# A change to a kernel

A Trainium2 kernel in Tile for eight cores. Each change is traced through the code before it is run; then its result is given, and at the end why.

## The inputs

From the reference program:

~~~python
kernel_name = 'mk_flamingo_gated_d1_seqx_r4_0bcec6'
~~~

The reference program's inputs, by name, type and shape, before any split over the cores:

~~~text
x: bfloat16 [2, 512, 1024]
ctx_4096: bfloat16 [2, 1024, 1024]
g_xattn: bfloat16 [1]
g_ffn: bfloat16 [1]
L0_xattn_x1_scale: bfloat16 [1]
L0_xattn_x1_zp: bfloat16 [1]
L0_xattn_x2_scale: bfloat16 [1]
L0_xattn_x2_zp: bfloat16 [1]
L0_ffn_W_base: bfloat16 [1024, 1024]
L0_ffn_b_base: bfloat16 [1024]
L0_ffn_W_gate: bfloat16 [8, 1024]
L0_ffn_W_thr: bfloat16 [1024]
L0_ffn_b_thr: bfloat16 [1]
L0_ffn_A_w: bfloat16 [8, 16, 1024]
L0_ffn_B_w: bfloat16 [8, 1024, 16]
~~~

## The kernel

This version passes the check below.

~~~python
from contextlib import ExitStack
import concourse.bass as bass
import concourse.tile as tile
from concourse import mybir
from concourse.masks import make_identity
from concourse.libnrt import (PhysicalAddress, logical_to_physical_core_id, get_dma_mask_from_physical)
F32 = mybir.dt.float32
BF = mybir.dt.bfloat16
U8 = mybir.dt.uint8
ALU = mybir.AluOpType
ACT = mybir.ActivationFunctionType
AX = mybir.AxisListType
ENG = mybir.EngineType
POOL = ENG.Pool
def input_shard_spec():
    return {
        "x": ("core_a", ("core_b", "hbm"), None),
        "ctx_4096": ("core_a", None, "hbm"),
        "L0_ffn_W_base": (("hbm", "core_b"), None),
        "L0_ffn_b_base": ("hbm",),
        "L0_ffn_B_w": (None, "hbm", None),
    }
def peers(arm):
    base = arm.logical - arm.logical % 8
    return arm.logical % 8, [PhysicalAddress.from_phys(logical_to_physical_core_id(base + r, arm.node_id_4))
                             for r in range(8)]
def kernel(tc, ins, outs):
    nc = tc.nc
    V, S, G, T = nc.vector, nc.scalar, nc.gpsimd, nc.tensor
    x, ctx = ins["x"], ins["ctx_4096"]
    W, b = ins["L0_ffn_W_base"], ins["L0_ffn_b_base"]
    Wg, Wt = ins["L0_ffn_W_gate"], ins["L0_ffn_W_thr"]
    A, B = ins["L0_ffn_A_w"], ins["L0_ffn_B_w"]
    out = outs[0]
    D = 1024
    with (
        tc.tile_pool(name="sb", bufs=1) as sb,
        tc.tile_pool(name="ps", bufs=2, space=bass.MemoryType.PSUM) as ps,
        tc.tile_pool(name="pa", bufs=1, space=bass.MemoryType.PSUM) as pa,
    ):
        manual = ExitStack()
        manual.enter_context(tc.manual_schedule(engines={ENG.PE, ENG.DVE, ENG.Activation, ENG.Pool, ENG.SP}))
        def sbt(shape, name, dt=BF):
            return sb.tile(shape, dt, name=name)
        xt = sbt([128, D], "xt")
        scal = sbt([128, 7], "scal")
        ctxt = sbt([128, 8, 512], "ctxt")
        def ld_scal(q, i):
            n = ["L0_xattn_x2_scale", "L0_xattn_x2_zp", "L0_xattn_x1_scale", "L0_xattn_x1_zp",
                 "g_xattn", "g_ffn", "L0_ffn_b_thr"][i]
            q.dma_start(out=scal[:, i:i + 1], in_=ins[n][:].unsqueeze(0).to_broadcast([128, 1]))
        def ld_ctx(k):
            nc.sync.dma_start(out=ctxt[:, 2 * k:2 * k + 2, :],
                              in_=ctx[0, k * 256:(k + 1) * 256, :].rearrange("(c p) d -> p c d", p=128))
        for h in range(2):
            nc.sync.dma_start(out=xt[:, h * 512:(h + 1) * 512], in_=x[0, :, h * 512:(h + 1) * 512])
        ld_ctx(0)
        ld_scal(nc.sync, 2)
        ld_scal(nc.sync, 3)
        for k in range(1, 4):
            ld_ctx(k)
        half = sbt([128, 1], "half", F32)
        V.memset(half[:], -0.5)
        dummy = sbt([128, 1], "dummy", F32)
        S.activation(out=dummy[:], in_=half[:], func=ACT.Tanh)
        apid = nc.scalar.partition_id()
        At = sbt([128, D], "At")
        for h, off in enumerate([(apid % 2) * 512, 512 - (apid % 2) * 512]):
            nc.scalar.dma_start(out=At[:, h * 512:(h + 1) * 512],
                                in_=A[:, :, bass.ds(off, 512)].rearrange("e r d -> (e r) d"))
        pid = nc.sync.partition_id()
        offs = [(pid % 2) * 512, 512 - (pid % 2) * 512]
        Gt = sbt([9, D], "Gt")
        Wn = [sbt([128, 2, 512], f"Wn{h}") for h in range(2)]
        Bt = sbt([128, 8, 64], "Bt")
        row = sbt([2, 512], "row")
        def ld_w(h):
            nc.sync.dma_start(out=Wn[h][:], in_=W[:, bass.ds(offs[h], 512)].rearrange("(c p) d -> p c d", p=128))
        ld_w(0)
        for h in range(2):
            sl, src = slice(h * 512, (h + 1) * 512), bass.ds(offs[h], 512)
            nc.sync.dma_start(out=Gt[0:8, sl], in_=Wg[:, src])
            nc.sync.dma_start(out=Gt[8:9, sl], in_=Wt[src].unsqueeze(0))
        xo = [sbt([128, 512], f"xo{s}") for s in range(2)]
        q1T = [sbt([128, 8, 128], f"q1T{s}") for s in range(2)]
        x1 = [[sbt([128, 4, 128], f"x1_{s}{h}") for h in range(2)] for s in range(2)]
        ev = [[sbt([128, 8, 256], f"ev{s}{f}") for f in range(2)] for s in range(2)]
        WT = [[sbt([128, 4, 256], f"WT{f}{h}") for h in range(2)] for f in range(2)]
        wsb = [sbt([128, 2], f"wsb{f}") for f in range(2)]
        shared = [*WT[0], *WT[1], *wsb, xo[0], xo[1], q1T[1], x1[0][1], x1[1][1], *ev[0], *ev[1]]
        ones = sbt([128, 128], "ones")
        V.memset(ones[:], 1.0)
        zrow = sbt([128, 512], "zrow")
        V.memset(zrow[:], 0.0)
        floor = sbt([128, 9], "floor", F32)
        V.memset(floor[:], 0.0)
        V.memset(floor[:, 8:9], 1e-30)
        vv = [sbt([128, 18], f"vv{s}", F32) for s in range(2)]
        for v in vv:
            V.memset(v[:, 8:9], 0.0)
        AT = sbt([128, 8, 138], "AT")
        V.memset(AT[:, :, 137:138], 1.0 / D)
        onesD = sbt([128, 128], "onesD")
        V.memset(onesD[:], 1.0 / D)
        for i in (0, 1, 4):
            ld_scal(nc.gpsimd, i)
        ident = sbt([128, 128], "ident")
        make_identity(nc, ident[:])
        for i in (5, 6):
            ld_scal(nc.gpsimd, i)
        def bank(name):
            return pa.tile([128, 512], F32, name=name)
        def bank16(name, pool=pa):
            return pool.tile([128, 8, 128], BF, name=name)
        wb = bank("B1")
        def warm(n):
            for _ in range(n):
                T.matmul(wb[:], ones[:], zrow[:], start=True, stop=True)
        with tc.collective(replica_groups=[list(range(8))], shared_outs=[t[:] for t in shared], sems=25) as cc:
            sems = list(cc.sems)
            sx, sq, s10, s11, sw0, sw1, sws = sems[0:7]
            done, done_out = sems[23:25]
            def send(pp, me, dst, out_ap, in_ap, sem, local=None):
                cc.remote_dma(out_ap, in_ap, remote_sem=sem, pid=pp[dst].pnc, routing_id=pp[dst].rid,
                              local_sem=local or done,
                              dma_engine_mask=get_dma_mask_from_physical(pp[me].phys, pp[dst].phys))
            def swap(out_ap, in_ap, sem):
                for arm in tc.SwitchCoreId([POOL], n=512):
                    me, pp = peers(arm)
                    send(pp, me, me ^ 1, out_ap, in_ap, sem)
                cc.wait_inc(sem, 16, acquire=[out_ap])
            sc = sbt([128, 16], "sc", F32)
            u1 = sbt([128, D], "u1", U8)
            q1 = sbt([128, D], "q1")
            u2 = sbt([128, 8, 512], "u2", U8)
            q2 = sbt([128, 8, 512], "q2")
            st = sbt([128, 2, 6], "st", F32)
            mv = sbt([128, 8], "mv", F32)
            def p1(e, k, n=1):
                o, i = u2[:, k:k + n, :], ctxt[:, k:k + n, :]
                if e is S:
                    e.activation(out=o, in_=i, func=ACT.Identity, scale=sc[:, 7:8], bias=sc[:, 1:2])
                else:
                    e.tensor_scalar(out=o, in0=i, scalar1=sc[:, 7:8], scalar2=sc[:, 1:2], op0=ALU.mult, op1=ALU.add)
            def p2(e, k, n=1):
                o, i = q2[:, k:k + n, :], u2[:, k:k + n, :]
                if e is S:
                    e.activation(out=o, in_=i, func=ACT.Identity, bias=sc[:, 13:14])
                elif e is G:
                    e.tensor_scalar(out=o, in0=i, scalar1=1.0, scalar2=sc[:, 13:14], op0=ALU.mult, op1=ALU.add)
                else:
                    e.tensor_scalar(out=o, in0=i, scalar1=sc[:, 1:2], scalar2=None, op0=ALU.subtract)
            warm(15)
            for h in range(2):
                V.bn_stats(out=st[:, h, :], in_=xt[:, h * 512:(h + 1) * 512])
            V.bn_aggr(out=mv[:, 0:2], in_=st[:].rearrange("p a b -> p (a b)"))
            V.tensor_scalar_add(out=mv[:, 2:3], in0=mv[:, 1:2], scalar1=1e-5)
            G.tensor_tensor(out=mv[:, 3:4], in0=mv[:, 2:3], in1=half[:], op=ALU.pow)
            V.tensor_copy(out=sc[:, 0:2], in_=scal[:, 0:2])
            V.reciprocal(out=sc[:, 7:8], in_=sc[:, 0:1])
            V.tensor_copy(out=sc[:, 2:4], in_=scal[:, 2:4])
            V.tensor_scalar(out=sc[:, 13:14], in0=sc[:, 1:2], scalar1=-1.0, scalar2=None, op0=ALU.mult)
            V.reciprocal(out=sc[:, 4:5], in_=sc[:, 2:3])
            S.activation(out=sc[:, 9:10], in_=scal[:, 4:5], func=ACT.Tanh)
            p1(S, 0)
            p1(G, 1)
            p2(G, 1)
            V.tensor_tensor(out=mv[:, 4:5], in0=mv[:, 3:4], in1=sc[:, 4:5], op=ALU.mult)
            V.scalar_tensor_tensor(out=mv[:, 6:7], in0=mv[:, 0:1], scalar=mv[:, 4:5], in1=sc[:, 3:4],
                                   op0=ALU.mult, op1=ALU.subtract, reverse1=True)
            V.scalar_tensor_tensor(out=sc[:, 11:12], in0=sc[:, 2:3], scalar=sc[:, 0:1], in1=sc[:, 9:10],
                                   op0=ALU.mult, op1=ALU.mult)
            V.tensor_scalar(out=u1[:, 0:512], in0=xt[:, 0:512], scalar1=mv[:, 4:5], scalar2=mv[:, 6:7],
                            op0=ALU.mult, op1=ALU.add)
            S.activation(out=u1[:, 512:], in_=xt[:, 512:], func=ACT.Identity, scale=mv[:, 4:5], bias=mv[:, 6:7])
            p2(S, 0)
            for arm in tc.SwitchCoreId([POOL], n=512):
                me, pp = peers(arm)
                h = me % 2
                send(pp, me, me ^ 1, xo[1][:], xt[:, (1 - h) * 512:(2 - h) * 512], sx)
                send(pp, me, me, xo[0][:], xt[:, h * 512:(h + 1) * 512], sx)
            cc.wait_inc(sx, 32, acquire=[xo[0][:], xo[1][:]])
            p1(G, 2)
            p1(S, 4, 2)
            P = [[bank(f"{n}{i}") for i in range(2)] for n in "AB"]
            begun = {}
            def mm1(s, k, last=False):
                for m in range(4):
                    l = xo[s][:, m * 128:(m + 1) * 128] if k is None else q2[:, k, m * 128:(m + 1) * 128]
                    r = ident[:] if k is None else q1T[s][:, k, :]
                    T.matmul(P[s][m // 2][:, (m % 2) * 128:(m % 2 + 1) * 128], l, r, start=(s, m // 2) not in begun,
                             stop=last, skip_group_check=True)
                    begun[s, m // 2] = True
            def put_x1(s):
                own, sq_ = [t[:].rearrange("p a b -> p (a b)") for t in (x1[s][0], sqv[s][0])]
                V.tensor_copy(out=own[:, 0:256], in_=P[s][0][:, 0:256])
                S.activation(out=own[:, 256:], in_=P[s][1][:, 0:256], func=ACT.Copy)
                V.tensor_tensor(out=sq_[:, 0:256], in0=own[:, 0:256], in1=own[:, 0:256], op=ALU.mult)
                S.activation(out=sq_[:, 256:], in_=P[s][1][:, 0:256], func=ACT.Square)
            def tps(t, src, n):
                for j in range(8):
                    T.transpose(t[:, j, 0:n], src[:, j * 128:(j + 1) * 128], ident[0:n, 0:n])
            tq = []
            for h in range(2):
                sl = slice(h * 512, (h + 1) * 512)
                V.tensor_scalar(out=q1[:, sl], in0=u1[:, sl], scalar1=sc[:, 3:4], scalar2=sc[:, 11:12],
                                op0=ALU.subtract, op1=ALU.mult)
                t = bank16("tp", ps)
                tq.append(t)
                for j in range(4):
                    T.transpose(t[:, j, :], q1[:, (4 * h + j) * 128:(4 * h + j + 1) * 128], ident[:])
            tA = bank16("HG0")
            tps(tA, At, 128)
            for h in range(2):
                V.tensor_copy(out=q1T[0][:, 4 * h:4 * h + 4, :], in_=tq[h][:, 0:4, :])
            swap(q1T[1][:], q1T[0][:], sq)
            G.memset(Wn[1][0:1, 0, 0:1], 0.0)
            G.memset(Bt[0:1, 0, 0:1], 0.0)
            ld_w(1)
            nc.sync.dma_start(out=Bt[:], in_=B[:, :, :].rearrange("e (p c) r -> p e (c r)", c=4))
            nc.sync.dma_start(out=row[1:2, :], in_=b[:].unsqueeze(0))
            p1(S, 6)
            p2(S, 6)
            p1(G, 3)
            p2(G, 3)
            p2(V, 2)
            p1(V, 7)
            p2(V, 4)
            p2(V, 5)
            p2(V, 7)
            S.activation(out=AT[:, :, 0:128], in_=tA[:], func=ACT.Copy)
            WM = [sbt([128, 4, 256], f"WM{h}") for h in range(2)]
            wsp = [sbt([128, 2], f"wsp{h}", F32) for h in range(2)]
            wsm = sbt([128, 2], "wsm")
            junk = sbt([128, 512], "junk")
            def share(outs_, in_ap, sem):
                for arm in tc.SwitchCoreId([POOL], n=512):
                    me, pp = peers(arm)
                    o = outs_[(me // 2) % 2]
                    cc.remote_dma_fused([bass.RemoteDMATransfer(
                        dma_engine_mask=0xffff, srcs=[in_ap],
                        dsts=[bass.Dst(o, rid=pp[r].rid, pnc=pp[r].pnc, write_sem=sem.sem) for r in (me, me ^ 2)])],
                        local_sem=done)
                cc.wait_inc(sem, 32, acquire=list(outs_))
            def w_weights(h):
                w_transposes(h)
                share([WT[0][h][:], WT[1][h][:]], WM[h][:], [sw0, sw1][h])
            def w_transposes(h):
                t = ps.tile([128, 4, 2, 128], BF, name="tp")
                for kk in range(4):
                    for c in range(2):
                        T.transpose(t[:, kk, c, :], Wn[h][:, c, kk * 128:(kk + 1) * 128], ident[:])
                S.activation(out=WM[h][:].rearrange("p a b -> p (a b)"), in_=t[:].rearrange("p a b c -> p (a b c)"),
                             func=ACT.Copy)
            sqv = [[sbt([128, 4, 128], f"sqv{s}{h}") for h in range(2)] for s in range(2)]
            Bc = sbt([128, 4, 8, 16], "Bc")
            for k in (1, 0, 2, None):
                mm1(0, k)
            w_weights(0)
            for k in (4, 6, 5, 7):
                mm1(0, k)
            mm1(0, 3, last=True)
            tG = bank16("HG1")
            tps(tG, Gt, 9)
            put_x1(0)
            V.tensor_copy(out=AT[:, :, 128:136], in_=tG[:, :, 0:8])
            V.tensor_scalar(out=AT[:, :, 136:137], in0=tG[:, :, 8:9], scalar1=0.5, scalar2=None, op0=ALU.mult)
            swap(x1[1][1][:], x1[0][0][:], s11)
            ts1 = sbt([128, 4, 138], "ts1")
            ts2 = sbt([128, 2, 138], "ts2")
            G.tensor_copy(out=Bc[:], in_=Bt[:].rearrange("p e (c r) -> p c e r", c=4))
            G.tensor_tensor(out=ts1[:], in0=AT[:, 0:4, :], in1=AT[:, 4:8, :], op=ALU.add)
            G.tensor_tensor(out=ts2[:], in0=ts1[:, 0:2, :], in1=ts1[:, 2:4, :], op=ALU.add)
            for k in (None, 0, 1, 2, 3, 4, 5, 6):
                mm1(1, k)
            mm1(1, 7, last=True)
            S.activation(out=sc[:, 10:11], in_=scal[:, 5:6], func=ACT.Tanh)
            for c in range(2):
                S.activation(out=junk[:], in_=Wn[0][:, c, :], func=ACT.Copy, accum_out=wsp[0][:, c:c + 1])
            V.tensor_scalar(out=sc[:, 12:13], in0=scal[:, 6:7], scalar1=0.5, scalar2=None, op0=ALU.mult)
            V.reduce_sum(out=wsp[1][:], in_=Wn[1][:], axis=AX.X)
            V.tensor_add(out=wsm[:], in0=wsp[0][:], in1=wsp[1][:])
            V.tensor_tensor(out=sqv[1][1][:], in0=x1[1][1][:], in1=x1[1][1][:], op=ALU.mult)
            put_x1(1)
            swap(x1[0][1][:], x1[1][0][:], s10)
            share([wsb[0][:], wsb[1][:]], wsm[:], sws)
            HG = [None, None]
            def hg(s, h, first):
                if first:
                    HG[s] = bank(f"HG{s}")
                for k in range(4 * h, 4 * h + 4):
                    T.matmul(HG[s][:, 0:138], x1[s][h][:, k % 4, :], AT[:, k, :], start=(first and k % 4 == 0),
                             stop=(not first and k % 4 == 3), skip_group_check=True)
            def sumsq(s):
                for k in range(8):
                    T.matmul(HG[s][:, 138:139], sqv[s][k // 4][:, k % 4, :], onesD[:, 0:1], start=False,
                             stop=(k == 7), skip_group_check=True)
            Y = [bank("B0"), bank("A0")]
            def yw(s, f, lo=0, hi=8):
                for k in range(lo, hi):
                    T.matmul(Y[s][:, f * 256:(f + 1) * 256], x1[s][k // 4][:, k % 4, :], WT[f][k // 4][:, k % 4, :],
                             start=(k == 0 and f == 0), stop=False, skip_group_check=True)
            R = [sbt([128, 512], f"R{s}") for s in range(2)]
            def resid(s):
                t = bank16(["HG1", "A1"][s])
                for m in range(4):
                    T.transpose(t[:, m, :], x1[s][0][:, m, :], ident[:])
                return t[:, 0:4, :].rearrange("p m d -> p (m d)")
            gv = [sbt([128, 16], f"gv{s}", F32) for s in range(2)]
            diag = [sbt([128, 128], f"diag{s}") for s in range(2)]
            hc = [sbt([128, 138], f"hc{s}", F32) for s in range(2)]
            hw = [sbt([128, 128], f"hw{s}") for s in range(2)]
            hwT = [sbt([128, 128], f"hwT{s}") for s in range(2)]
            ms = [sbt([128, 2], f"ms{s}") for s in range(2)]
            msT = [sbt([2, 128], f"msT{s}") for s in range(2)]
            def stats(s):
                g, H = gv[s], HG[s]
                yield V.tensor_scalar(out=g[:, 0:1], in0=H[:, 137:138], scalar1=-1.0, scalar2=None, op0=ALU.mult)
                yield V.scalar_tensor_tensor(out=g[:, 2:3], in0=g[:, 0:1], scalar=g[:, 0:1], in1=H[:, 138:139],
                                             op0=ALU.mult, op1=ALU.subtract, reverse1=True)
                yield V.tensor_scalar(out=g[:, 2:3], in0=g[:, 2:3], scalar1=0.0, scalar2=1e-5, op0=ALU.max, op1=ALU.add)
                G.tensor_tensor(out=g[:, 3:4], in0=g[:, 2:3], in1=half[:], op=ALU.pow)
                yield V.scalar_tensor_tensor(out=hc[s][:], in0=sA[:], scalar=g[:, 0:1], in1=H[:, 0:138],
                                             op0=ALU.mult, op1=ALU.add)
                yield V.reduce_max(out=g[:, 4:5], in_=hc[s][:, 128:136], axis=AX.X)
                yield V.tensor_scalar(out=hc[s][:, 128:136], in0=hc[s][:, 128:136], scalar1=g[:, 4:5], scalar2=None,
                                      op0=ALU.subtract)
                yield V.tensor_copy(out=ms[s][:, 0:1], in_=g[:, 0:1])
            def gate(s):
                g, v = gv[s], vv[s]
                S.activation(out=g[:, 7:8], in_=hc[s][:, 136:137], func=ACT.Tanh, scale=g[:, 3:4], bias=sc[:, 12:13])
                S.activation(out=v[:, 0:8], in_=hc[s][:, 128:136], func=ACT.Exp, scale=g[:, 3:4],
                             accum_out=g[:, 6:7])
                yield V.tensor_tensor(out=ms[s][:, 1:2], in0=g[:, 2:3], in1=g[:, 3:4], op=ALU.mult)
                yield V.tensor_tensor(out=g[:, 12:13], in0=sc[:, 10:11], in1=g[:, 3:4], op=ALU.mult)
                yield V.tensor_scalar(out=g[:, 7:8], in0=g[:, 7:8], scalar1=0.0625, scalar2=0.0625,
                                      op0=ALU.mult, op1=ALU.add)
                yield V.tensor_tensor(out=g[:, 7:8], in0=g[:, 7:8], in1=g[:, 6:7], op=ALU.mult)
                yield V.scalar_tensor_tensor(out=v[:, 9:18], in0=v[:, 0:9], scalar=g[:, 7:8], in1=floor[:],
                                             op0=ALU.subtract, op1=ALU.max, accum_out=g[:, 8:9])
                yield V.reciprocal(out=g[:, 9:10], in_=g[:, 8:9])
                yield V.tensor_tensor(out=hw[s][:].rearrange("p (e r) -> p e r", e=8),
                                      in0=hc[s][:, 0:128].rearrange("p (e r) -> p e r", e=8),
                                      in1=v[:, 9:17].unsqueeze(2).to_broadcast([128, 8, 16]), op=ALU.mult)
                yield V.tensor_scalar(out=diag[s][:], in0=ident[:], scalar1=g[:, 9:10], scalar2=None, op0=ALU.mult)
            def run(*gens):
                gens = list(gens)
                while gens:
                    for one in list(gens):
                        if next(one, None) is None:
                            gens.remove(one)
            def ms_rows(s):
                t = bank16("A1")
                T.transpose(t[0:2, 0, :], ms[s][:], ident[:])
                S.activation(out=msT[s][:], in_=t[0:2, 0, :], func=ACT.Copy)
            def hw_rows(s):
                t = ps.tile([128, 512], F32, name="tp")
                T.matmul(t[:, 0:128], hw[s][:], diag[s][:], start=True, stop=True)
                V.tensor_copy(out=hwT[s][:], in_=t[:, 0:128])
            BT = sbt([128, 128, 4], "BT")
            BTf = BT[:].rearrange("p o c -> p (o c)")
            def low_rank(s, f):
                sl = slice(f * 256, (f + 1) * 256)
                T.matmul(Y[s][:, sl], msT[s][:], row[:, sl], start=False, stop=False, skip_group_check=True)
                T.matmul(Y[s][:, sl], hwT[s][:], BTf[:, sl], start=False, stop=True, skip_group_check=True)
            def finish(s, f):
                sl = slice(f * 256, (f + 1) * 256)
                e = ev[s][f]
                V.scalar_tensor_tensor(out=e[:, s, :], in0=Y[s][:, sl], scalar=gv[s][:, 12:13], in1=R[s][:, sl],
                                       op0=ALU.mult, op1=ALU.add)
                q = 7 + 4 * (2 * s + f)
                for arm in tc.SwitchCoreId([POOL], n=512):
                    me, pp = peers(arm)
                    if me == 0:
                        cc.wait_inc(sems[q], 16, acquire=[e[:, 1 ^ s, :]])
                        cc.wait_inc(sems[q + 1], 32, acquire=[e[:, 2:4, :]])
                        cc.wait_inc(sems[q + 2], 16, acquire=[e[:, 4:6, :]])
                        cc.wait_inc(sems[q + 3], 16, acquire=[e[:, 6:8, :]])
                    else:
                        send(pp, me, 0, e[:, me ^ s, :], e[:, s, :], sems[q + me // 2], done_out)
                        if (s, f) == (0, 1):
                            n = get_dma_mask_from_physical(pp[me].phys, pp[0].phys).bit_count()
                            cc.wait_inc(done_out, 4 * n, acquire_for_writing=[ev[i][j][:, i, :] for i in (0, 1) for j in (0, 1)],
                                        block_collective=True)
            sA = sbt([128, 138], "sA", F32)
            hg(1, 1, True)
            tB = bank16("tp", ps)
            for c in range(4):
                T.transpose(tB[:, c, :], Bc[:, c, :, :].rearrange("p e r -> p (e r)"), ident[:])
            S.activation(out=BT[:].rearrange("p o c -> p c o"), in_=tB[:, 0:4, :], func=ACT.Copy, scale=2.0)
            hg(1, 0, False)
            sumsq(1)
            t = bank("A1")
            for k in range(2):
                T.matmul(t[:, 0:138], ones[:], ts2[:, k, :], start=(k == 0), stop=(k == 1))
            V.tensor_copy(out=sA[:], in_=t[:, 0:138])
            w_transposes(1)
            yw(1, 0, 0, 4)
            r1 = resid(1)
            tr = bank16("B1")
            for i in range(4):
                T.transpose(tr[0:1, i, :], wsb[i // 2][:, i % 2:i % 2 + 1], ident[:])
            hg(0, 0, True)
            hg(0, 1, False)
            yw(1, 1, 0, 4)
            run(stats(1))
            share([WT[0][1][:], WT[1][1][:]], WM[1][:], sw1)
            G.tensor_tensor(out=sqv[0][1][:], in0=x1[0][1][:], in1=x1[0][1][:], op=ALU.mult)
            sumsq(0)
            gates = [gate(1), gate(0)]
            next(gates[0])
            S.activation(out=row[0:1, :].rearrange("p (c n) -> p c n", c=4), in_=tr[0:1, 0:4, :], func=ACT.Copy)
            S.activation(out=R[1][:], in_=r1, func=ACT.Copy)
            yw(0, 0, 0, 4)
            yw(1, 0, 4, 8)
            run(gates[0], stats(0))
            ms_rows(1)
            hw_rows(1)
            yw(1, 1, 4, 8)
            cc.wait_inc(done, 128, acquire_for_writing=[xt[:], q1T[0][:], x1[0][0][:], x1[1][0][:], WM[0][:], WM[1][:],
                                                        wsm[:]], block_collective=True)
            low_rank(1, 0)
            low_rank(1, 1)
            finish(1, 0)
            finish(1, 1)
            r0 = resid(0)
            S.activation(out=R[0][:], in_=r0, func=ACT.Copy)
            yw(0, 0, 4, 8)
            yw(0, 1)
            run(gates[1])
            ms_rows(0)
            hw_rows(0)
            low_rank(0, 0)
            low_rank(0, 1)
            finish(0, 0)
            finish(0, 1)
        manual.close()
        oap = out[:, :, :]
        with tc.If(pid == 0):
            before = []
            for s, f in ((1, 0), (1, 1), (0, 0), (0, 1)):
                for lo in (0, 2, 4, 6):
                    off = oap.offset + lo * 131072 + s * 512 + f * 256
                    step = 131072 - 512 if s else 131072 + 512
                    dst = bass.AP(oap.tensor, off, [[1024, 128], [step, 2], [1, 256]])
                    st_ = nc.sync.dma_start(out=dst, in_=ev[s][f][:, lo:lo + 2, :])
                    for other in before:
                        tc.declare_no_dep(st_.ins, other.ins, reason="the regions interleave but are disjoint")
                    before.append(st_)
~~~

## The check

Each version is built for the chip and then run in the instruction-level simulator with its race detector on. The run must end, and the outputs must be finite and agree with the reference within bounds. A version can fail by a data race, a semaphore race, a deadlock, NaN or inf, wrong values, a read of memory that it has not written, or a refusal by the build. The simulator fills memory that was never written with NaN and refuses most reads of bytes that still belong to an earlier tile. Tile gives a tile its slot at its first write; tiles of one tag take their slots in the order in which the code first writes them, while other ready work may be reordered; a deadlock over slots is found when the kernel is built.

## Change 1, to the kernel above

~~~diff
--- before.py
+++ after.py
@@ -116,10 +116,10 @@
         def warm(n):
             for _ in range(n):
                 T.matmul(wb[:], ones[:], zrow[:], start=True, stop=True)
-        with tc.collective(replica_groups=[list(range(8))], shared_outs=[t[:] for t in shared], sems=25) as cc:
+        with tc.collective(replica_groups=[list(range(8))], shared_outs=[t[:] for t in shared], sems=16) as cc:
             sems = list(cc.sems)
             sx, sq, s10, s11, sw0, sw1, sws = sems[0:7]
-            done, done_out = sems[23:25]
+            done, done_out = sems[7:9]
             def send(pp, me, dst, out_ap, in_ap, sem, local=None):
                 cc.remote_dma(out_ap, in_ap, remote_sem=sem, pid=pp[dst].pnc, routing_id=pp[dst].rid,
                               local_sem=local or done,
@@ -350,7 +350,7 @@
                         if next(one, None) is None:
                             gens.remove(one)
             def ms_rows(s):
-                t = bank16("A1")
+                t = bank16("tp", ps)
                 T.transpose(t[0:2, 0, :], ms[s][:], ident[:])
                 S.activation(out=msT[s][:], in_=t[0:2, 0, :], func=ACT.Copy)
             def hw_rows(s):
@@ -359,30 +359,41 @@
                 V.tensor_copy(out=hwT[s][:], in_=t[:, 0:128])
             BT = sbt([128, 128, 4], "BT")
             BTf = BT[:].rearrange("p o c -> p (o c)")
+            def means(s, f):
+                sl = slice(f * 256, (f + 1) * 256)
+                T.matmul(Y[s][:, sl], msT[s][:], row[:, sl], start=False, stop=False, skip_group_check=True)
             def low_rank(s, f):
                 sl = slice(f * 256, (f + 1) * 256)
-                T.matmul(Y[s][:, sl], msT[s][:], row[:, sl], start=False, stop=False, skip_group_check=True)
                 T.matmul(Y[s][:, sl], hwT[s][:], BTf[:, sl], start=False, stop=True, skip_group_check=True)
             def finish(s, f):
                 sl = slice(f * 256, (f + 1) * 256)
                 e = ev[s][f]
                 V.scalar_tensor_tensor(out=e[:, s, :], in0=Y[s][:, sl], scalar=gv[s][:, 12:13], in1=R[s][:, sl],
                                        op0=ALU.mult, op1=ALU.add)
-                q = 7 + 4 * (2 * s + f)
+                first = (s, f) == (1, 0)
+                arrive = sems[9:13] if first else [sems[[15, 14, None, 13][2 * s + f]]] * 4
                 for arm in tc.SwitchCoreId([POOL], n=512):
                     me, pp = peers(arm)
                     if me == 0:
-                        cc.wait_inc(sems[q], 16, acquire=[e[:, 1 ^ s, :]])
-                        cc.wait_inc(sems[q + 1], 32, acquire=[e[:, 2:4, :]])
-                        cc.wait_inc(sems[q + 2], 16, acquire=[e[:, 4:6, :]])
-                        cc.wait_inc(sems[q + 3], 16, acquire=[e[:, 6:8, :]])
+                        if first:
+                            for sem, n, lo in zip(arrive, (16, 32, 16, 16), (0, 2, 4, 6)):
+                                cc.wait_inc(sem, n, acquire=[e[:, lo:lo + 2, :] if lo else e[:, 1 ^ s, :]])
+                        else:
+                            cc.wait_inc(arrive[0], 80, acquire=[e[:, 0:8, :]])
                     else:
-                        send(pp, me, 0, e[:, me ^ s, :], e[:, s, :], sems[q + me // 2], done_out)
+                        send(pp, me, 0, e[:, me ^ s, :], e[:, s, :], arrive[me // 2], done_out)
                         if (s, f) == (0, 1):
                             n = get_dma_mask_from_physical(pp[me].phys, pp[0].phys).bit_count()
                             cc.wait_inc(done_out, 4 * n, acquire_for_writing=[ev[i][j][:, i, :] for i in (0, 1) for j in (0, 1)],
                                         block_collective=True)
             sA = sbt([128, 138], "sA", F32)
+            def square_peer():
+                x_, q_ = [t[:].rearrange("p a b -> p (a b)") for t in (x1[0][1], sqv[0][1])]
+                G.tensor_tensor(out=q_[:, 0:256], in0=x_[:, 0:256], in1=x_[:, 0:256], op=ALU.mult)
+                S.activation(out=q_[:, 256:], in_=x_[:, 256:], func=ACT.Square)
+            def take(gen, n):
+                for _ in range(n):
+                    next(gen)
             hg(1, 1, True)
             tB = bank16("tp", ps)
             for c in range(4):
@@ -390,45 +401,52 @@
             S.activation(out=BT[:].rearrange("p o c -> p c o"), in_=tB[:, 0:4, :], func=ACT.Copy, scale=2.0)
             hg(1, 0, False)
             sumsq(1)
+            square_peer()
+            w_transposes(1)
             t = bank("A1")
             for k in range(2):
                 T.matmul(t[:, 0:138], ones[:], ts2[:, k, :], start=(k == 0), stop=(k == 1))
+            st1, st0, gt1, gt0 = stats(1), stats(0), gate(1), gate(0)
+            take(st1, 3)
             V.tensor_copy(out=sA[:], in_=t[:, 0:138])
-            w_transposes(1)
+            run(st1)
+            hg(0, 0, True)
+            hg(0, 1, False)
+            sumsq(0)
+            take(st0, 3)
+            share([WT[0][1][:], WT[1][1][:]], WM[1][:], sw1)
             yw(1, 0, 0, 4)
-            r1 = resid(1)
             tr = bank16("B1")
             for i in range(4):
                 T.transpose(tr[0:1, i, :], wsb[i // 2][:, i % 2:i % 2 + 1], ident[:])
-            hg(0, 0, True)
-            hg(0, 1, False)
+            r1 = resid(1)
             yw(1, 1, 0, 4)
-            run(stats(1))
-            share([WT[0][1][:], WT[1][1][:]], WM[1][:], sw1)
-            G.tensor_tensor(out=sqv[0][1][:], in0=x1[0][1][:], in1=x1[0][1][:], op=ALU.mult)
-            sumsq(0)
-            gates = [gate(1), gate(0)]
-            next(gates[0])
+            next(gt1)
             S.activation(out=row[0:1, :].rearrange("p (c n) -> p c n", c=4), in_=tr[0:1, 0:4, :], func=ACT.Copy)
+            ms_rows(1)
+            yw(0, 0, 0, 4)
+            run(gt1, st0)
+            yw(1, 0, 4, 8)
+            yw(1, 1, 4, 8)
+            next(gt0)
             S.activation(out=R[1][:], in_=r1, func=ACT.Copy)
-            yw(0, 0, 0, 4)
-            yw(1, 0, 4, 8)
-            run(gates[0], stats(0))
-            ms_rows(1)
+            means(1, 0)
+            means(1, 1)
             hw_rows(1)
-            yw(1, 1, 4, 8)
             cc.wait_inc(done, 128, acquire_for_writing=[xt[:], q1T[0][:], x1[0][0][:], x1[1][0][:], WM[0][:], WM[1][:],
                                                         wsm[:]], block_collective=True)
             low_rank(1, 0)
             low_rank(1, 1)
             finish(1, 0)
             finish(1, 1)
+            run(gt0)
             r0 = resid(0)
             S.activation(out=R[0][:], in_=r0, func=ACT.Copy)
+            ms_rows(0)
             yw(0, 0, 4, 8)
             yw(0, 1)
-            run(gates[1])
-            ms_rows(0)
+            means(0, 0)
+            means(0, 1)
             hw_rows(0)
             low_rank(0, 0)
             low_rank(0, 1)
@@ -439,11 +457,16 @@
         with tc.If(pid == 0):
             before = []
             for s, f in ((1, 0), (1, 1), (0, 0), (0, 1)):
-                for lo in (0, 2, 4, 6):
-                    off = oap.offset + lo * 131072 + s * 512 + f * 256
-                    step = 131072 - 512 if s else 131072 + 512
-                    dst = bass.AP(oap.tensor, off, [[1024, 128], [step, 2], [1, 256]])
-                    st_ = nc.sync.dma_start(out=dst, in_=ev[s][f][:, lo:lo + 2, :])
+                step = 131072 - 512 if s else 131072 + 512
+                base = oap.offset + s * 512 + f * 256
+                if (s, f) == (1, 0):
+                    parts = [(base + lo * 131072, step, 2, ev[s][f][:, lo:lo + 2, :]) for lo in (0, 2, 4, 6)]
+                else:
+                    parts = [(base + i * step, 262144, 4, ev[s][f][:].rearrange("p (j i) c -> p i j c", i=2)[:, i, :, :])
+                             for i in (0, 1)]
+                for off, stride, n, src in parts:
+                    dst = bass.AP(oap.tensor, off, [[1024, 128], [stride, n], [1, 256]])
+                    st_ = nc.sync.dma_start(out=dst, in_=src)
                     for other in before:
                         tc.declare_no_dep(st_.ins, other.ins, reason="the regions interleave but are disjoint")
                     before.append(st_)
~~~

### Trace

1. The diff, hunk by hunk.
 - Collective: `sems=25` becomes 16, and `done, done_out` become `sems[7:9]`.
 - `ms_rows`: its tile moves from tag `A1` to `tp` (2 slots).
 - `low_rank`: its `msT` matmul moves into `means`. `finish` takes `arrive` semaphores; three of the four pieces use one semaphore and one wait of 80 over `e[:, 0:8, :]`. New `square_peer` (G and S halves of `sqv[0][1]`) and `take`.
 - Main sequence: reordered around generators `st1, st0, gt1, gt0`.
 - Output: three pieces leave as two DMAs of four slots instead of four DMAs of two.

2. Semaphore indices. Used: 0-6 by name, 7 and 8 for `done, done_out`, 9-12 by `sems[9:13]`. `[15, 14, None, 13][2 * s + f]` gives (0,0)→15, (0,1)→14, (1,1)→13. The `None` at index 2 belongs to (1,0), and the conditional expression never evaluates it there. Sixteen distinct indices, the highest being 15: they fit.

3. Can the wait of 80 be met, and only by all the senders? The old waits were 16 for core 1, 32 for cores 2 and 3, 16 for 4 and 5, and 16 for 6 and 7. Increments follow the engine mask (`4 * n` with `bit_count()` for the local side), so the total per piece is 16+32+16+16 = 80. Each of the three pieces has its own semaphore, so no increment of another piece lands on it, and 80 requires every sender's full count. The Trainium skill's DMA page warns that two DMAs sharing a semaphore make a partial count meaningless; here only the full total is waited on. The first piece keeps the four old counts.

4. Does `acquire=[e[:, 0:8, :]]` clash with core 0's own slot? Core 0's V writes `e[:, s, :]` before the switch; the sending arms read that very region, so the Pool block already depends on V. Senders write `me ^ s` with me from 1 to 7, never s. The acquire adds only an order after V. The output DMA then follows both.

5. `done` at 128: the sends are two on `sx`, then `sq`, `s11`, `s10` (5×16 = 80), and three shares (48). All still precede the wait on Pool, including the moved `share` of `WM[1]`. The total is 128. `done_out` still gets four sends per nonzero core and waits `4 * n` after the last.

6. Generators. `st0 = stats(0)` is created while `HG[0]` is still `None`; does `H` capture that? The body runs only at the first `next`, in `take(st0, 3)`, which follows `hg(0, 0, True)`. `take(st1, 3)` runs three V instructions; the fourth step issues the `G.tensor_tensor` pow and the `hc` operation reading `sA`. `V.tensor_copy(out=sA[:], ...)` stands between `take(st1, 3)` and `run(st1)`, so `sA` is written before either reader. `stats` yields seven times, so no `StopIteration` arises.

7. `ms`: column 0 is the last step of `stats`; column 1 is the first V step of `gate`. `run(st1)` and `next(gt1)` precede `ms_rows(1)`. `run(gt1, st0)` and `next(gt0)` precede `ms_rows(0)`. `hw` and `diag` for 1 finish in `run(gt1, st0)` before `hw_rows(1)`; for 0 in `run(gt0)`. `gv[0][:, 12:13]` is written in `run(gt0)` before `finish(0, 0)`.

8. `square_peer`: `x_` is `x1[0][1]`, acquired by Pool in the `s10` swap, and S gets a dependency on it. Columns 0:256 and 256:512 cover all 4×128. Operands are SBUF, legal for G and S. `sumsq(0)` follows and reads both halves.

9. Slots of `tp`, in writing order: tq0→0, tq1→1, transposes of `Wn[0]`→0, `tB`→1, transposes of `Wn[1]`→0, `ms_rows(1)`→1, `hw_rows(1)`→0, `ms_rows(0)`→1, `hw_rows(0)`→0. Each previous user is drained by an S or V copy issued earlier in code: BT frees `tB`, the `WM[1]` copy frees slot 0, and so on. No reader of an old tile comes after its successor.

10. Tag `A1`: `P[0][1]`, the ones-times-`ts2` tile read by the `sA` copy, then `resid(1)`. V reaches the `sA` copy after three steps needing only `sumsq(1)`, which PE issued earlier, so PE waiting at `resid(1)` closes no circle. `B1`: `wb`, `P[1][1]`, `tr`, read by the row copy. `HG1`: `tG`, `HG[1]`, `resid(0)`, after every `H` read of `stats(1)`.

11. Cross-engine circles. V's `take(st0, 3)` needs `sumsq(0)`, which needs `square_peer`; S issues that before any gate instruction, and Pool before the pow operations. The pow for s=0 sits on Pool behind the send of `share(... sw1)`, which needs only `WM[1]` on this core. PE's `ms_rows(1)` waits for V's gate step, after `sumsq(0)` on PE. On core 0 Pool stalls in `finish(1, 0)`, but no later compute before the end uses G: `run(gt0)` has only S and V.

12. Accumulation in Y. `yw(1, 0, 0, 4)` starts bank `A0`; `yw(1, 1, 0, 4)` uses `start=False`. By the Trainium skill's PSUM page the starting matmul clears the bits of the whole bank, so the second half's first write overwrites. `means` comes after all eight k steps of both halves, `low_rank` after that. For s=0, `yw(0, 0, 0, 4)` starts `B0`, and `yw(0, 1)` and `means(0, f)` follow. `row[0]` is written by S before `means(1, 0)`; `row[1]` by the early DMA. Every term is added once. `resid` and `ms_rows` transposes clear bits only in their own banks.

13. Output. Old slot 2j+i went to `base + 2j*131072 + i*step`. New: `base + i*step` with stride 262144 over j, and the source view `p i j c` at i has shape [128, 4, 256]. Same map. The largest index for s=0, f=1: 256+131584+3*262144+127*1024+255 = 1048575, the last element of 8×131072. The no-dependency list pairs regions that stay disjoint.

14. Weighing: no fault followed through. The riskiest new access is the merged arrival wait, closed by 16+32+16+16 = 80 on a semaphore of its own; next is the late binding of `HG[0]`, closed by `take(st0, 3)` standing after `hg(0, 0, True)`. The forecast is a pass.

Verdict before the run: it passes the check (chance of passing: 88 in 100).

### Result

The version passed the check.

## Why change 1 passed

A near version deadlocked:

~~~text
concourse.bass_interp.DeadlockException: Deadlock detected!
Tile A1_4613 (needed by I-4614, InstMatmult from kernel.py::354) is waiting for a slot of tag 'A1' (without tag= or offset=, a tile's tag is its name) of pool 'pa' (bufs=1); all of that tag's slots are held by A1_4600.
If the tiles on a line above must be live at the same time, raise bufs= for their tag or give some of them another tag.
Core 0, ins I-4615, InstActivation from kernel.py::355 deadlocked waiting for instruction I-4614, InstMatmult from kernel.py::354 to complete in instruction I-4615
[cut]
~~~

From that version to this one:

~~~diff
--- before.py
+++ after.py
@@ -351,5 +351,5 @@
                             gens.remove(one)
             def ms_rows(s):
-                t = bank16("A1")
+                t = bank16("tp", ps)
                 T.transpose(t[0:2, 0, :], ms[s][:], ident[:])
                 S.activation(out=msT[s][:], in_=t[0:2, 0, :], func=ACT.Copy)
~~~

The easiest place to break is `ms_rows(1)`, now called before `S.activation(out=R[1][:], in_=r1, func=ACT.Copy)`. `resid(1)` has just filled `bank16(["HG1", "A1"][s])`, and `r1` holds the single `A1` slot of `pa` until that copy reads it.

The near version kept `t = bank16("A1")` in `ms_rows`. Its transpose then needs the slot held by `r1`. The `msT` activation waits for the transpose, and the `R[1]` copy that would free the slot stands behind that activation on the same engine, under `tc.manual_schedule`.

The message says this: A1_4613, needed by I-4614, waits on A1_4600, and I-4615, InstActivation, waits for I-4614. By the code A1_4600 is the `r1` tile, the last `A1` tile written before the one in `ms_rows(1)`; the message gives only its number. The rule, one slot for `bufs=1`, comes from the message.

The line that keeps it right is `t = bank16("tp", ps)`. That pool has two slots, and the earlier `tp` tiles, `tB` and the `w_transposes(1)` tile, are read by `S.activation` calls issued before `ms_rows(1)`. The earlier passing kernel could use `A1` because the `R[1]` copy stood before `ms_rows(1)`. This deadlock is found while building, so nothing reaches a chip.

The trace in hindsight. Step 9 decided it by walking the `tp` slots; step 10 listed `A1` but never noted that `ms_rows(1)` now precedes the `R[1]` copy, so the risk that the near version shows went unnamed and step 14 ranked another first.

Step 4, "The acquire adds only an order after V": it makes core 0's later accesses of `e` wait for the count of 80. Step 11, "On core 0 Pool stalls in `finish(1, 0)`": that `cc.wait_inc` lacks `block_collective=True`, so it holds no engine. For the same reason step 8's "acquired by Pool" is wrong: the `s10` wait runs on no engine, and the G and S reads of `x1[0][1]` each wait for its count.

Recounted and true: 80 arrivals, 128 on `done`, the last index 1048575. The pass settles the merged wait of 80 and the late `HG[0]` for the simulator.

To carry over. When a reorder moves a helper that takes a PSUM tile ahead of the copy that frees an earlier tile, check that the helper's tag is not the one-slot tag still held, since its own activation may stand in front of that copy on the same engine.
